# Attention phase: new slot order and PSUM bank assignment for the miscellaneous tensor-engine jobs, with logits computed earlier and jobs placed before the weighing matmul

A Trainium2 kernel in raw Bass, reviewed for correctness before it was run.

## The reference

~~~python
import numpy as np
import jax
import jax.numpy as jnp
def _softmax(x, axis=-1):
    return jax.nn.softmax(x, axis=axis)
def _gelu(x):
    return jax.nn.gelu(x, approximate=True)
def _silu(x):
    return jax.nn.silu(x)
def _sigmoid(x):
    return jax.nn.sigmoid(x)
def _layernorm(x, axis=-1, eps=1e-05):
    m = jnp.mean(x, axis=axis, keepdims=True)
    v = jnp.var(x, axis=axis, keepdims=True)
    return (x - m) / jnp.sqrt(v + eps)
def _scatter_add(tgt, idx, src, axis=0):
    return tgt.at[idx].add(src)
def _segment_sum(src, seg, n):
    return jax.ops.segment_sum(src, seg, n)
kernel_name = 'mk_adaln_ffn_d1_seqx_r4_c89a0a'
def setup_inputs(seed: int=0):
    np.random.seed(seed)
    _w = jnp.asarray
    def _rec_inputs():
        import jax
        import jax.numpy as jnp
        _rk = jax.random.key(seed)
        x = 7.22e-05 + 1 * jax.random.normal(jax.random.fold_in(_rk, 1), (16, 256, 512), jnp.float32)
        _lenS = 256 - jax.random.randint(jax.random.fold_in(_rk, 7), (16,), 0, max(1, 256 // 4) + 1, jnp.int32)
        _lenS2 = 256 - jax.random.randint(jax.random.fold_in(_rk, 8), (16,), 0, max(1, 256 // 4) + 1, jnp.int32)
        cond_2048 = jax.random.bernoulli(jax.random.fold_in(_rk, 11), 0.5063, (16, 512)).astype(jnp.float32)
        return (x, cond_2048)
    x, cond_2048 = _rec_inputs()
    def _L0_cond_setup():
        import jax, jax.numpy as jnp
        import numpy as np
        NH = 8
        NEG = -1e+30
        key = jax.random.key(seed)
        k1, k2, k3, k4 = jax.random.split(key, 4)
        B, D, T = (4, 256, 512)
        x = jax.random.normal(k1, (B, D, T), dtype=jnp.float32)
        mask = jax.random.randint(k2, (B, T), 0, 2).astype(jnp.float32)
        lim = float(np.sqrt(6.0 / (D + D)))
        Wq = jax.random.uniform(k3, (D, D), dtype=jnp.float32, minval=-lim, maxval=lim)
        Wo = jax.random.uniform(k4, (D, D), dtype=jnp.float32, minval=-lim, maxval=lim)
        return {'x': x, 'mask': mask, 'Wq': Wq, 'Wo': Wo}
    _L0_cond_all = _L0_cond_setup()
    _L0_cond_in = {k: v for k, v in _L0_cond_all.items() if k in ('Wq', 'Wo')}
    del _L0_cond_all
    def _L0_ffn_setup():
        import jax, jax.numpy as jnp
        import numpy as np
        B, S, D, I, E, K = (4, 256, 512, 256, 8, 2)
        key = jax.random.key(seed)
        ks = jax.random.split(key, 7)
        def w(k, shape, fan_in):
            return jax.random.normal(k, shape, dtype=jnp.float32) * fan_in ** (-0.5)
        return {'hidden_states': jax.random.normal(ks[0], (B, S, D), dtype=jnp.float32), 'router_w': w(ks[1], (D, E), D), 'gate_up_w': w(ks[2], (E, D, 2 * I), D), 'down_w': w(ks[3], (E, I, D), I), 'shared_gate_w': w(ks[4], (D, I), D), 'shared_up_w': w(ks[5], (D, I), D), 'shared_down_w': w(ks[6], (I, D), I)}
    _L0_ffn_all = _L0_ffn_setup()
    _L0_ffn_in = {k: v for k, v in _L0_ffn_all.items() if k in ('router_w', 'gate_up_w', 'down_w', 'shared_gate_w', 'shared_up_w', 'shared_down_w')}
    del _L0_ffn_all
    return {'x': x, 'cond_2048': cond_2048, 'L0_cond_Wq': _L0_cond_in['Wq'], 'L0_cond_Wo': _L0_cond_in['Wo'], 'L0_ffn_router_w': _L0_ffn_in['router_w'], 'L0_ffn_gate_up_w': _L0_ffn_in['gate_up_w'], 'L0_ffn_down_w': _L0_ffn_in['down_w'], 'L0_ffn_shared_gate_w': _L0_ffn_in['shared_gate_w'], 'L0_ffn_shared_up_w': _L0_ffn_in['shared_up_w'], 'L0_ffn_shared_down_w': _L0_ffn_in['shared_down_w']}
def reference(x, cond_2048, L0_cond_Wq, L0_cond_Wo, L0_ffn_router_w, L0_ffn_gate_up_w, L0_ffn_down_w, L0_ffn_shared_gate_w, L0_ffn_shared_up_w, L0_ffn_shared_down_w):
    import jax
    import jax.numpy as jnp
    def _L0_cond_ref(x, mask, Wq, Wo):
        import jax, jax.numpy as jnp
        import numpy as np
        NH = 8
        NEG = -1e+30
        B, D, T = x.shape
        dk = D // NH
        scale = 1.0 / jnp.sqrt(jnp.asarray(dk, x.dtype))
        xt = jnp.transpose(x, (0, 2, 1))
        q = xt @ Wq.T
        qh = q.reshape(B, T, NH, dk).transpose(0, 2, 1, 3)
        scores = scale * jnp.einsum('bhqd,bhkd->bhqk', qh, qh)
        cmask = mask[:, None, None, :]
        rmask = mask[:, None, :, None]
        logits = (scores * cmask + (1.0 - cmask) * NEG) * rmask
        attn = jax.nn.softmax(logits, axis=-1)
        ctx = jnp.einsum('bhqk,bhkd->bhqd', attn, qh)
        ctx = ctx.transpose(0, 2, 1, 3).reshape(B, T, D)
        out = ctx @ Wo.T
        return jnp.transpose(out, (0, 2, 1))
    def _L0_ffn_ref(hidden_states, router_w, gate_up_w, down_w, shared_gate_w, shared_up_w, shared_down_w):
        import jax, jax.numpy as jnp
        import numpy as np
        B, S, D, I, E, K = (4, 256, 512, 256, 8, 2)
        Bb, Ss, Dd = hidden_states.shape
        x = hidden_states.reshape(-1, Dd)
        T = x.shape[0]
        shared = jax.nn.silu(x @ shared_gate_w) * (x @ shared_up_w) @ shared_down_w
        logits = x @ router_w
        top_val, top_idx = jax.lax.top_k(logits, K)
        probs = jnp.zeros_like(logits).at[jnp.arange(T)[:, None], top_idx].set(jax.nn.sigmoid(top_val))
        xin = probs.T[:, :, None] * x[None]
        gu = jnp.einsum('etd,edf->etf', xin, gate_up_w)
        gate, up = jnp.split(gu, 2, axis=-1)
        h = jax.nn.silu(gate) * up
        expert_out = jnp.einsum('eti,eid->etd', h, down_w)
        combined = shared + expert_out.sum(axis=0)
        return combined.reshape(Bb, Ss, Dd)
    x = x + _L0_ffn_ref(_L0_cond_ref(x, cond_2048, L0_cond_Wq, L0_cond_Wo), L0_ffn_router_w, L0_ffn_gate_up_w, L0_ffn_down_w, L0_ffn_shared_gate_w, L0_ffn_shared_up_w, L0_ffn_shared_down_w)
    return x
_drawn_inputs = setup_inputs
def setup_inputs(seed=0):
    import zlib
    import numpy as np
    out = dict(_drawn_inputs(seed))
    spreads = {}
    factors = {}
    for name, (base, spread) in spreads.items():
        noise = np.random.default_rng([zlib.crc32(name.encode()), seed]).standard_normal(out[name].shape)
        drawn = base * np.exp(spread * noise) if base else spread * noise
        out[name] = jnp.asarray(drawn.astype(out[name].dtype))
    for name, factor in factors.items():
        out[name] = (out[name] * factor).astype(out[name].dtype)
    return out
~~~

## The kernel before

This version passed the check below.

Parts that the change does not touch are left out, as marked.

~~~python
from contextlib import ExitStack
import numpy as np
import concourse.bass as bass
from concourse import mybir
ALU = mybir.AluOpType
ACT = mybir.ActivationFunctionType
AX = mybir.AxisListType
F32 = mybir.dt.float32
F32R = mybir.dt.float32r
I32 = mybir.dt.int32
P = 128
BANK = 512
DK = 32
NEG = -1e30
LOWEST = -3.0e38
FIRST, MIDDLE, LAST = range(3)
MISC = [("k1_0", 0, 0), ("q1_0", 1, 1), ("k1_1", 2, 0), ("prev_ctx1_1", 3, 1), ("q1_1", 4, 0), ("max0_1", 4, 1), ("next_q0", 5, 0),
        ("prev_normed1", 6, 1), ("prev_hid0", 6, 0), ("prev_hid1", 7, 1), ("k1_2", 9, 1),
        ("q1_2", 10, 0), ("prev_hidT0", 10, 1), ("ctx0_0", 11, 0), ("k1_3", 12, 1), ("max1_0", 12, 0),
        ("q1_3", 13, 1), ("prev_hidT1", 14, 0),
        ("k0_0", 16, 0), ("q0_0", 17, 1), ("k0_1", 18, 0), ("ctx0_1", 19, 1), ("q0_1", 20, 0), ("max1_1", 20, 1),
        ("normed0", 22, 1), ("prev_router", 22, 0), ("next_q1", 23, 0), ("k0_2", 25, 1), ("q0_2", 26, 0),
        ("ctx1_0", 27, 0), ("k0_3", 28, 1), ("next_max0_0", 28, 0), ("q0_3", 29, 1)]
MISC_SETUP = [("wqT", 0), ("woT", 1), ("maskT", 0), ("q0", 0)]     + [(f"s0{c}_{h}", i) for h in range(4) for i, c in enumerate("kq")] + [("q1", 0), ("max0", 1)]
MISC_TAIL = [("tail_ctx1", 0), ("tail_normed", 1), ("tail_hid0", 0), ("tail_hid1", 1), ("tail_hidT0", 1),
             ("tail_hidT1", 0), ("tail_router", 1)]
BANK_OF = dict([(m[0], m[-1]) for m in MISC + MISC_SETUP + MISC_TAIL])
def misc_list(kind):
    return [m for m in MISC
            if not (kind == FIRST and m[0].startswith("prev"))
            and not (kind == LAST and (m[0].startswith("next") or m[0][:2] in ("k0", "q0")))]
def in_bank(uses, name):
    return [m[0] for m in uses if m[-1] == BANK_OF[name]]
def misc_count(b, kind, name):
    before = len(in_bank(MISC_SETUP, name))
    if kind != FIRST:
        before = before + len(in_bank(misc_list(FIRST), name)) + len(in_bank(misc_list(MIDDLE), name)) * (b - 1)
    return before + in_bank(misc_list(kind), name).index(name)
def setup_count(name):
    return in_bank(MISC_SETUP, name).index(name)
def tail_count(rows, name):
    return len(in_bank(MISC_SETUP, name)) + len(in_bank(misc_list(FIRST), name)) + len(in_bank(misc_list(LAST), name)) \
        + len(in_bank(misc_list(MIDDLE), name)) * (rows - 2) + in_bank(MISC_TAIL, name).index(name)
def fp32r(value):
    return float((np.float32(value).view(np.uint32) & np.uint32(0xFFFFF000)).view(np.float32))
def build(nc, x, cond, wq, wo, router_w, gate_up_w, down_w, sh_gate_w, sh_up_w, sh_down_w, out, stop_after=9):
    B, D, T = x.shape
    E, _, F2 = gate_up_w.shape
    I = F2 // 2
    KD = D // P
    KT = T // P
    NQ = T // P
    G = D // P
    TOKENS = B * D
    TT = TOKENS // P
    SCALE = float(DK) ** -0.5
    assert T == BANK and KD == G == 2
    ctx = ExitStack()
    with ctx:
        def sb(name, shape, dt=F32):
            return ctx.enter_context(nc.sbuf_tensor(name, shape, dt))
        def sem(name):
            return ctx.enter_context(nc.semaphore(name))
        bank = [ctx.enter_context(nc.psum_tensor(f"bank{i}", [P, BANK], F32)) for i in range(8)]
        hidden = nc.dram_tensor("hidden_dram", [TOKENS, T], F32)
# ... lines 66 to 72 left out
        def sb(name, shape, dt=F32):
            return attention.enter_context(nc.sbuf_tensor(name, shape, dt))
        HPU = 4
        NJ = HPU * NQ
        BIAS_ROWS = 5
        MASK_ONE = 2.0 ** 50
        MASK_NEG = fp32r(NEG / SCALE / BIAS_ROWS / MASK_ONE)
        R_MASK, R_MAX = 3 * DK, 3 * DK + BIAS_ROWS
        K_MAX, K_ALL = R_MAX, R_MAX + 2
# ... lines 82 to 96 left out
        vals = [sb(f"vals{g}", [P, NQ, HPU, 2 * DK]) for g in range(G)]
        row_max = [sb(f"row_max{g}", [P, NJ]) for g in range(G)]
        max_hi = sb("max_hi", [2 * NQ, P], F32R)
        max_lo = sb("max_lo", [2 * NQ, P], F32R)
# ... lines 101 to 111 left out
        max_loaded = [sem(f"max_loaded{g}") for g in range(G)]
        ident_cleared = sem("ident_cleared")
        ident_ready = sem("ident_ready")
        ones_ready = sem("ones_ready")
        written = [sem(f"misc_written{i}") for i in range(2)]
        emptied = [sem(f"misc_emptied{i}") for i in range(2)]
        vals_ready = sem("vals_ready")
        cols_cleared = sem("cols_cleared")
        mask_copied = sem("mask_copied")
        cols_ready = sem("cols_ready")
        qm_ready = sem("qm_ready")
        hi_ready = sem("hi_ready")
        logits_written = sem("logits_written")
        logits_reduced = sem("logits_reduced")
        max_hi_ready = sem("max_hi_ready")
        keys_written = sem("keys_written")
        probs_ready = sem("probs_ready")
        weighed = sem("weighed")
        ctx_copied = sem("ctx_copied")
        inv_ready = sem("inv_ready")
        hidden_stored = sem("hidden_stored")
        pool_waits_passed = sem("pool_waits_passed")
        sp_waits_passed = sem("sp_waits_passed")
        block = attention.enter_context(nc.Block())
        def rows(eng, body):
            body(0, FIRST)
            with eng.Fori(1, B - 1) as b:
                body(b, MIDDLE)
            body(B - 1, LAST)
        def is_int(n, m):
            return isinstance(n, int) and n == m
        def tail(name):
            return tail_count(B, name)
        def four(m):
            return m[:, :].rearrange("p (k c) -> p k c", c=P)
        @block.sync
        def _(sp):
            def load_max(b, g, two, name, count):
                i = BANK_OF[name]
                sp.wait_ge(emptied[i], count + 1)
                for i, part in enumerate((max_hi, max_lo)):
                    dst = q_stack[g][R_MAX + i:R_MAX + i + 1, 2 * two:2 * two + 2, :]
                    sp.dma_start(dst.bitcast(F32).rearrange("o h (q p) -> o (h q) p", p=P), part[:, :].bitcast(F32))\
                        .then_inc(max_loaded[g], 16)
            def store_hidden(b, copied):
                for i in range(2):
                    sp.wait_ge(emptied[i], copied[i])
                    sp.sem_inc(sp_waits_passed, 1)
                sp.dma_start(hidden[bass.ds(b * D, D), :].rearrange("(k p) t -> p k t", p=P), hid[:, :, :])\
                    .then_inc(hidden_stored, 16)
            sp.sem_inc(hidden_stored, 16)
            sp.dma_start(w_nat[:, 0, :, :], wq.rearrange("(m p) d -> p m d", p=P)).then_inc(weights_loaded[0], 16)
            sp.dma_start(x_row[:, :, :], x[0].rearrange("(k p) t -> p k t", p=P)).then_inc(x_loaded, 16)
            sp.dma_start(mask_nat[:, :], cond.rearrange("b (q p) -> (b q) p", p=P)).then_inc(mask_loaded, 16)
            sp.dma_start(w_nat[:, 1, :, :], wo.rearrange("(m p) d -> p m d", p=P)).then_inc(weights_loaded[1], 16)
            sp.dma_start(router_sb[:, :, :], router_w.rearrange("(k p) e -> p k e", p=P)).then_inc(router_loaded, 16)
            load_max(0, 0, 0, "max0", setup_count("max0"))
            for dst, src in zip(shared_in, (sh_gate_w, sh_up_w)):
                sp.dma_start(dst[:, :, :], src.rearrange("(k p) i -> p k i", p=P)).then_inc(shared_loaded, 16)
            sp.dma_start(shared_out[:, :, :], sh_down_w.rearrange("(k p) d -> p k d", p=P)).then_inc(shared_loaded, 16)
            def body(b, kind):
                if kind != LAST:
                    sp.wait_ge(qm_ready, 2 * b + 2)
                    sp.sem_inc(sp_waits_passed, 1)
                    sp.dma_start(x_row[:, :, :], x[bass.ds(b + 1, 1)].rearrange("o (k p) t -> p (o k) t", p=P))\
                        .then_inc(x_loaded, 16)
                load_max(b, 0, 1, "max0_1", misc_count(b, kind, "max0_1"))
                if kind != FIRST:
                    store_hidden(b - 1, [misc_count(b, kind, f"prev_hid{i}") + 1 for i in range(2)])
                load_max(b, 1, 0, "max1_0", misc_count(b, kind, "max1_0"))
                load_max(b, 1, 1, "max1_1", misc_count(b, kind, "max1_1"))
                if kind != LAST:
                    load_max(b + 1, 0, 0, "next_max0_0", misc_count(b, kind, "next_max0_0"))
            rows(sp, body)
            store_hidden(B - 1, [tail(f"tail_hid{i}") + 1 for i in range(2)])
            sp.wait_ge(hidden_stored, 16 * B + 16)
        @block.gpsimd
        def _(pool):
# ... lines 190 to 193 left out
            def split(b, g, name, copied):
# ... lines 195 to 204 left out
                m = mask_now[:, :].unsqueeze(2).unsqueeze(3).broadcast_to([P, NQ, HPU, BIAS_ROWS])
                nc.gpsimd.tensor_scalar(q_cols[g][:, :, :, R_MASK:R_MAX], m, MASK_ONE, None, ALU.mult)\
                    .then_inc(cols_ready, 1)
                nc.gpsimd.tensor_scalar(k_cols[g][:, :, :, R_MASK:R_MAX], m, -MASK_NEG, MASK_NEG, ALU.mult, ALU.add)\
# ... lines 209 to 214 left out
            def values(u, g, steps_before):
                if steps_before is not None:
                    pool.wait_ge(weighed, steps_before)
                    pool.sem_inc(pool_waits_passed, 1)
# ... lines 219 to 222 left out
            split(0, 0, "q0", setup_count("q0") + 1)
            values(0, 0, None)
            split(0, 1, "q1", setup_count("q1") + 1)
            def body(b, kind):
                values(2 * b + 1, 1, None if kind == FIRST else 2 * NJ * b)
                if kind != LAST:
                    split(b + 1, 0, "next_q0", misc_count(b, kind, "next_q0") + 1)
                    values(2 * b + 2, 0, 2 * NJ * b + NJ)
                    split(b + 1, 1, "next_q1", misc_count(b, kind, "next_q1") + 1)
            rows(pool, body)
        @block.tensor
        def _(pe):
# ... lines 235 to 260 left out
            def hidden_half(m, e, copied):
                pe.wait_ge(emptied[BANK_OF["prev_normed1"]], copied)
                for g in range(G):
                    last = nc.tensor.matmul(m[:, :], woT[:, g, e * P:(e + 1) * P], ctxn[:, g, :],
# ... lines 265 to 276 left out
            def use(name, count, f, *args):
# ... lines 278 to 280 left out
                f(misc[i], *args).then_inc(written[i], 1)
            def use_misc(b, kind, slot):
                for name, s, _ in misc_list(kind):
                    if s != slot:
                        continue
                    c = misc_count(b, kind, name)
                    u = 2 * b
                    done = lambda n: misc_count(b, kind, n) + 1
                    job = {
                        "prev_ctx1_1": (turn_ctx, u - 1, 1), "ctx0_0": (turn_ctx, u, 0),
                        "ctx0_1": (turn_ctx, u, 1), "ctx1_0": (turn_ctx, u + 1, 0),
                        "max0_1": (turn_max, u, 0, 1), "max1_0": (turn_max, u + 1, 1, 0),
                        "max1_1": (turn_max, u + 1, 1, 1), "next_max0_0": (turn_max, u + 2, 0, 0),
                        "prev_normed1": (turn_normed, "prev_ctx1_1", "prev_ctx1_1"), "normed0": (turn_normed, "ctx0_1", "ctx0_1"),
                        "next_q0": (project_q, b + 1, 0), "next_q1": (project_q, b + 1, 1)}
                    if name[1] in "01" and name[0] in "qk":
                        h, g = int(name[-1]), int(name[1])
                        j = (turn_cols, u + 1 if g else u + 2, (q_cols if name[0] == "q" else k_cols)[g], h)
                    elif name.startswith("prev_hid") or name == "prev_router":
                        if name == "prev_router":
                            j = (route, [done("prev_hidT0"), done("prev_hidT1")])
                        elif "T" in name:
                            j = (turn_hidden, int(name[-1]), done(f"prev_hid{name[-1]}"))
                        else:
                            j = (hidden_half, int(name[-1]), done("prev_normed1"))
                    else:
                        j = job[name]
                        if j[0] is turn_normed:
                            j = (turn_normed, j[1], done(j[2]))
                    use(name, c, *j)
            def find_logits(u, g, two, i):
                n = 4 * NQ * u + 2 * NQ * two + i
                h, q = 2 * two + i // NQ, i % NQ
                if not (isinstance(n, int) and n < 2):
                    pe.wait_ge(logits_reduced, n - 1)
                nc.tensor.matmul(logit_bank[i % 2][:, :], q_stack[g][0:K_MAX, h, q * P:(q + 1) * P],
                                 k_stack[g][0:K_MAX, h, :], start=True, stop=True).then_inc(logits_written, 1)
            def stack_ready(name, count):
                pe.wait_ge(emptied[BANK_OF[name]], count + 1)
            def head_and_block(j):
                two, k, h = j // (2 * NQ), (j // 2) % NQ, j % 2
                return two, k, 2 * two + h, h
            def find_keys(b, g, j):
                n = NJ * (2 * b + g) + j
                two, k, h, _ = head_and_block(j)
                if j == 2:
                    pe.wait_ge(vals_ready, 2 * b + g + 1)
                if j % (2 * NQ) == 0:
                    pe.wait_ge(max_loaded[g], 64 * b + 32 * (two + 1))
                if not (isinstance(n, int) and n < 2):
                    pe.wait_ge(probs_ready, n - 1)
                nc.tensor.matmul(key_bank[j % 2][:, :], k_stack[g][0:K_ALL, h, k * P:(k + 1) * P],
                                 q_stack[g][0:K_ALL, h, :], start=True, stop=True).then_inc(keys_written, 1)
            def weigh(u, g, j):
                n = NJ * u + j
                two, k, h, half = head_and_block(j)
                pe.wait_ge(probs_ready, n + 1)
                if k == 0 and half == 0:
                    if not (isinstance(u, int) and 2 * u + two < 2):
                        pe.wait_ge(ctx_copied, 2 * u + two - 1)
                nc.tensor.matmul(ctx_bank[two][half * 64:half * 64 + 64, :], vals[g][:, k, h, :],
                                 probsT[j % 4][:, :], start=(k == 0), stop=(k == NQ - 1)).then_inc(weighed, 1)
            pe.wait_ge(ident_ready, 1)
            for i, name in enumerate(("wqT", "woT")):
                pe.wait_ge(weights_loaded[i], 16)
                last = None
                for k in range(KD):
                    for m in range(KD):
                        c = k * D + m * P
                        last = turn(misc[BANK_OF[name]][:, c:c + P], w_nat[:, i, m, k * P:(k + 1) * P])
                last.then_inc(written[BANK_OF[name]], 1)
            pe.wait_ge(mask_loaded, 16)
            use("maskT", setup_count("maskT"), lambda m: turn(m[:, 0:B * NQ], mask_nat[:, :], B * NQ))
            pe.wait_ge(emptied[BANK_OF["wqT"]], 1)
            use("q0", setup_count("q0"), project_q, 0, 0)
            for name, _ in MISC_SETUP:
                if name.startswith("s0"):
                    use(name, setup_count(name), turn_cols, 0, (q_cols if name[2] == "q" else k_cols)[0], int(name[-1]))
                if name == "q1":
                    use(name, setup_count(name), project_q, 0, 1)
            for name, _ in MISC_SETUP:
                if name.startswith("s0"):
                    stack_ready(name, setup_count(name))
            for i in range(2 * NQ):
                find_logits(0, 0, 0, i)
            use("max0", setup_count("max0"), turn_max, 0, 0, 0)
            pe.wait_ge(router_loaded, 16)
            pe.wait_ge(ones_ready, G)
            pe.wait_ge(emptied[BANK_OF["woT"]], setup_count("woT") + 1)
            def body(b, kind):
                for s in range(2 * NJ):
                    g, j = divmod(s, NJ)
                    u = 2 * b + g
                    last_unit = kind == LAST and g == 1
                    if j in (0, 2) and (kind != FIRST or g == 1):
                        h = 2 + j // 2
                        if g == 1:
                            for c in "kq":
                                stack_ready(f"{c}1_{h}", misc_count(b, kind, f"{c}1_{h}"))
                    if j in (8, 10) and not last_unit:
                        h = (j - 8) // 2
                        for c in "kq":
                            name = f"{c}1_{h}" if g == 0 else f"{c}0_{h}"
                            stack_ready(name, misc_count(b, kind, name))
                    def logits(i):
                        if j % 8 < NQ:
                            if j < 8:
                                find_logits(u, g, 1, 2 * j + i)
                            elif not last_unit:
                                find_logits(u + 1, 1 - g, 0, 2 * (j - 8) + i)
                    logits(0)
                    find_keys(b, g, j)
                    logits(1)
                    if kind != FIRST or s >= 2:
                        if j >= 2:
                            weigh(u, g, j - 2)
                        else:
                            weigh(u - 1, 1 - g, j - 2 + NJ)
                    use_misc(b, kind, s)
            rows(pe, body)
            u = 2 * B - 1
            for j in (NJ - 2, NJ - 1):
                weigh(u, 1, j)
            use("tail_ctx1", tail("tail_ctx1"), turn_ctx, u, 1)
            use("tail_normed", tail("tail_normed"), turn_normed, "tail_ctx1", tail("tail_ctx1") + 1)
            for e in range(2):
                use(f"tail_hid{e}", tail(f"tail_hid{e}"), hidden_half, e, tail("tail_normed") + 1)
            for e in range(2):
                use(f"tail_hidT{e}", tail(f"tail_hidT{e}"), turn_hidden, e, tail(f"tail_hid{e}") + 1)
            use("tail_router", tail("tail_router"), route, [tail(f"tail_hidT{e}") + 1 for e in range(2)])
        @block.scalar
        def _(act):
            def empty(name, count, dst, view=lambda m: m[:, :]):
                i = BANK_OF[name]
                act.wait_ge(written[i], count + 1)
                nc.scalar.activation(dst, view(misc[i]), ACT.Copy).then_inc(emptied[i], 1)
            def empty_q(name, count, u):
                if not is_int(u, 0):
                    act.wait_ge(qm_ready, u)
                    act.wait_ge(vals_ready, u)
                empty(name, count, q_nat[:, :, :], four)
            def upper(u, g):
                act.wait_ge(qm_ready, u + 1)
                whole = qm[:, :, :].rearrange("p k (h d) -> p k h d", h=HPU)
                for cols, at in ((q_cols[g], 0), (q_cols[g], 2 * DK), (k_cols[g], 0), (k_cols[g], DK)):
                    nc.scalar.activation(cols[:, :, :, at:at + DK].bitcast(F32R), whole, ACT.Copy)\
                        .then_inc(hi_ready, 1)
            def empty_stack(name, count, stack, h):
                empty(name, count, stack[:, h, :])
            def upper_max(name, count, n):
                i = BANK_OF[name]
                act.wait_ge(written[i], count + 1)
                if not is_int(n, 0):
                    u2, g, two = max_place(n)
# ... lines 435 to 439 left out
            def exp(n, j):
                act.wait_ge(keys_written, n + 1)
                if not (isinstance(n, int) and n < 4):
                    act.wait_ge(weighed, n - 3)
                nc.scalar.activation(probsT[j % 4][:, :], key_bank[j % 2][:, :], ACT.Exp, scale=SCALE)\
                    .then_inc(probs_ready, 1)
            def copy_ctx(u, two):
                act.wait_ge(weighed, NJ * u + 2 * NQ * (two + 1))
                nc.scalar.activation(ctx_raw[two][:, :], ctx_bank[two][:, :], ACT.Copy).then_inc(ctx_copied, 1)
            def empty_misc(b, kind, slot):
                for name, s, _ in misc_list(kind):
                    if s != slot:
                        continue
                    c = misc_count(b, kind, name)
                    if name in ("next_q0", "next_q1"):
                        empty_q(name, c, 2 * b + 2 + int(name[-1]))
                    elif name[0] == "k":
                        empty_stack(name, c, k_stack[int(name[1])], int(name[-1]))
                    elif name == "prev_normed1":
                        empty(name, c, ctxn[:, 1, :])
                    elif name == "normed0":
                        empty(name, c, ctxn[:, 0, :])
                    elif name == "prev_hid0":
                        act.wait_ge(hidden_stored, 16 * b)
                        empty(name, c, hid[:, 0, :])
                    elif name == "prev_hidT0":
                        empty(name, c, hidT[:, 0, :, :], four)
                    elif name == "max0_1":
                        upper_max(name, c, (b, 0, 0))
                    elif name == "max1_0":
                        upper_max(name, c, (b, 0, 1))
                    elif name == "max1_1":
                        upper_max(name, c, (b, 1, 0))
                    elif name == "next_max0_0":
                        upper_max(name, c, (b, 1, 1))
            empty("wqT", 0, wqT[:, :, :], lambda m: m[:, :].rearrange("p (k c) -> p k c", k=KD))
# ... lines 476 to 485 left out
            def body(b, kind):
                for s in range(2 * NJ):
                    g, j = divmod(s, NJ)
                    exp(NJ * (2 * b + g) + j, j)
                    if j == 1 and (kind != FIRST or g == 1):
                        copy_ctx(2 * b + g - 1, 1)
                    if j == 2 * NQ + 1:
                        copy_ctx(2 * b + g, 0)
                    empty_misc(b, kind, s)
                    if j == 7 and kind != LAST:
                        upper(2 * b + 2 + g, g)
            rows(act, body)
# ... lines 498 to 503 left out
        def _(dve):
            def empty(name, count, dst, view=lambda m: m[:, :]):
                i = BANK_OF[name]
                dve.wait_ge(written[i], count + 1)
                nc.vector.tensor_copy(dst, view(misc[i])).then_inc(emptied[i], 1)
            def reduce(u, g, two, i):
                dve.wait_ge(logits_written, 4 * NQ * u + 2 * NQ * two + i + 1)
                c = 2 * NQ * two + i
# ... lines 512 to 529 left out
            def empty_misc(b, kind, slot):
                for name, s, _ in misc_list(kind):
                    if s != slot:
                        continue
                    c = misc_count(b, kind, name)
                    if name[0] == "q":
                        empty(name, c, q_stack[int(name[1])][:, int(name[-1]), :])
                    elif name == "prev_hid1":
                        dve.wait_ge(hidden_stored, 16 * b)
                        empty(name, c, hid[:, 1, :])
                    elif name == "prev_hidT1":
                        empty(name, c, hidT[:, 1, :, :], four)
                    elif name == "prev_router":
                        empty(name, c, logits_all[:, bass.ds((b - 1) * KD, KD), :],
                              lambda m: m[:, 0:KD * E].rearrange("p (k e) -> p k e", k=KD))
                    elif name == "max0_1":
                        lower_max(name, c, 4 * b + 1)
                    elif name == "max1_0":
                        lower_max(name, c, 4 * b + 2)
                    elif name == "max1_1":
                        lower_max(name, c, 4 * b + 3)
                    elif name == "next_max0_0":
                        lower_max(name, c, 4 * b + 4)
                    elif name == "prev_ctx1_1":
                        normalise(name, c, 2 * b - 1, 1)
                    elif name == "ctx0_0":
                        normalise(name, c, 2 * b, 0)
                    elif name == "ctx0_1":
                        normalise(name, c, 2 * b, 1)
                    elif name == "ctx1_0":
                        normalise(name, c, 2 * b + 1, 0)
            for g in range(G):
                nc.vector.memset(k_cols[g][:, :, :, R_MAX:P], 1.0).then_inc(cols_cleared, 1)
                nc.vector.memset(q_cols[g][:, :, :, R_MAX:P], 0.0).then_inc(cols_cleared, 1)
                nc.vector.memset(vals[g][:, :, :, DK:2 * DK], 1.0).then_inc(ones_ready, 1)
            for name, _ in MISC_SETUP:
                if name.startswith("s0q"):
                    empty(name, setup_count(name), q_stack[0][:, int(name[-1]), :])
            for i in range(2 * NQ):
                reduce(0, 0, 0, i)
            lower_max("max0", setup_count("max0"), 0)
            def body(b, kind):
                for s in range(2 * NJ):
                    g, j = divmod(s, NJ)
                    u = 2 * b + g
                    for i in range(2):
                        if j < NQ:
                            reduce(u, g, 1, 2 * j + i)
                        if 8 <= j < 8 + NQ and not (kind == LAST and g == 1):
                            reduce(u + 1, 1 - g, 0, 2 * (j - 8) + i)
                    empty_misc(b, kind, s)
            rows(dve, body)
            normalise("tail_ctx1", tail("tail_ctx1"), 2 * B - 1, 1)
            dve.wait_ge(hidden_stored, 16 * B)
            empty("tail_hid1", tail("tail_hid1"), hid[:, 1, :])
            empty("tail_hidT1", tail("tail_hidT1"), hidT[:, 1, :, :], four)
            empty("tail_router", tail("tail_router"), logits_all[:, (B - 1) * KD:B * KD, :],
                  lambda m: m[:, 0:KD * E].rearrange("p (k e) -> p k e", k=KD))
        attention.close()
        NT = -(-(2 * TOKENS + E * (P - 1)) // (2 * P)) * 2
        KI = I // P
        def sb(name, shape, dt=F32):
            return ctx.enter_context(nc.sbuf_tensor(name, shape, dt))
        gate_up_sb = sb("gate_up_sb", [P, E * KT, F2])
        down_sb = sb("down_sb", [P, E * KI, T])
        experts_loaded = sem("experts_loaded")
        slot_token = sb("slot_token", [P, NT], I32)
        slot_prob = sb("slot_prob", [P, NT])
        tile_expert = sb("tile_expert", [1, NT], I32)
        token_slot = sb("token_slot", [P, 2, TT], I32)
        expert_rows = nc.dram_tensor("expert_rows_dram", [NT * P, T], F32)
        routing = ExitStack()
        ctx.enter_context(routing)
        with routing:
            def rb(name, shape, dt=F32):
                return routing.enter_context(nc.sbuf_tensor(name, shape, dt))
            AT_ONCE = 4
            expert_no = rb("expert_no", [P, TT, E])
            before_e = rb("before_e", [P, E, E])
            tile_no = rb("tile_no", [P, NT])
            place_no = rb("place_no", [P, P])
            token_no = rb("token_no", [P, TT])
            place_i = rb("place_i", [P, P], I32)
            earlier = rb("earlier", [P, P])
            ones = rb("ones", [P, P])
# ... lines 615 to 640 left out
            def rsem(name):
                return routing.enter_context(nc.semaphore(name))
# ... lines 643 to 690 left out
            def _(dve):
# ... lines 692 to 715 left out
                dve.wait_ge(sigm_ready, 1)
                link(v.tensor_scalar(sigm[:, :, :], sigm[:, :, :], 1.0, None, ALU.add))
                link(v.reciprocal(prob[:, :, :], sigm[:, :, :]))
                dve.wait_ge(counted, 1)
# ... lines 720 to 727 left out
                link(v.tensor_tensor(slots[:, :, :], spare[:, :, :],
                                     bank[0][:, 0:TT * E].rearrange("p (t e) -> p t e", e=E), ALU.add))
                link(v.tensor_scalar(rest[:, 0, :], inclusive[:, TT - 1, :], 1.0 / P, None, ALU.mult))
                link(v.tensor_tensor(over[:, :, :], rest[:, 0, :].unsqueeze(2).broadcast_to([P, E, TT]),
                                     tile_no[:, 0:TT].unsqueeze(1).broadcast_to([P, E, TT]), ALU.is_gt))
# ... lines 733 to 748 left out
                link(v.tensor_copy(slot_i[:, :, :], slot_f[:, :, :]))
                v.tensor_scalar(s_tile_i[:, :, :], slot_i[:, :, :], P.bit_length() - 1, None, ALU.logical_shift_right)
                link(v.tensor_scalar(s_place_i[:, :, :], slot_i[:, :, :], P - 1, None, ALU.bitwise_and))
                v.tensor_copy(s_tile[:, :, :], s_tile_i[:, :, :])
                link(v.tensor_copy(s_place[:, :, :], s_place_i[:, :, :]))
                for n in range(2 * TT):
                    c, t = divmod(n, TT)
                    if n >= AT_ONCE:
                        dve.wait_ge(pair_added, n - AT_ONCE + 1)
                    v.tensor_scalar(at_place[n % AT_ONCE][:, :], place_no[:, :], s_place[:, c, t:t + 1], None, ALU.is_equal)
                    v.tensor_scalar(at_tile[n % AT_ONCE][:, 0, :], tile_no[:, :], s_tile[:, c, t:t + 1],
                                    token_no[:, t:t + 1], ALU.is_equal, ALU.mult)
# ... lines 761 to 767 left out
        with experts:
            def eb(name, shape, dt=F32):
                return [experts.enter_context(nc.sbuf_tensor(f"{name}{i}", shape, dt)) for i in range(2)]
            def esem(name):
                return experts.enter_context(nc.semaphore(name))
# ... lines 773 to 804 left out
            def first(n):
                return isinstance(n, int) and n < 2
            def exists(n):
                return not isinstance(n, int) or 0 <= n < NT
            @block3.gpsimd
            def _(pool):
                def step(n, i):
# ... lines 812 to 818 left out
                    pool.sem_inc(pool_waits_passed, 1)
                    nc.gpsimd.indirect_dma_start(rows_in[i][:, :], None, hidden[:, :],
                                                 bass.IndirectOffsetOnAxis(ap=row_no[i][:, 0:1], axis=0))\
                        .then_inc(gathered[i], 16)
                tiles(pool, step)
            @block3.vector
            def _(dve):
                def scale_rows(n, i):
                    dve.wait_ge(gathered[i], 8 * (n - i) + 16)
                    if not first(n):
                        dve.wait_ge(in_turned, n - 1)
                    nc.vector.tensor_scalar(rows_scaled[i][:, :], rows_in[i][:, :], row_prob[i][:, 0:1], None, ALU.mult)\
                        .then_inc(scaled, 1)
                def combine(n, i):
# ... lines 833 to 944 left out
        with shared:
            def fb(name, shape, dt=F32):
                return [shared.enter_context(nc.sbuf_tensor(f"{name}{i}", shape, dt)) for i in range(2)]
            def fsem(name):
                return shared.enter_context(nc.semaphore(name))
# ... lines 950 to 981 left out
            def first_rows(b, n=2):
                return isinstance(b, int) and b < n
            def is_row(b):
                return not isinstance(b, int) or 0 <= b < B
            out_rows = out.rearrange("b d t -> (b d) t")
            @block4.sync
# ... lines 988 to 1009 left out
            def _(act):
                def copy_tokens(b, i):
                    for h in range(2):
                        act.wait_ge(tok_turned, 2 * b + h + 1)
                        if h == 0 and not first_rows(b):
                            act.wait_ge(up_done, b - 1)
                        nc.scalar.activation(tokT[i][:, 2 * h:2 * h + 2, :],
# ... lines 1017 to 1083 left out
            def _(pool):
                def step(b, i):
                    if not is_row(b):
                        return
                    for h in range(KD):
# ... lines 1089 to 1096 left out
                        for c in range(2):
                            nc.gpsimd.indirect_dma_start(expert_row[c][h][:, :], None, expert_rows[:, :],
                                                         bass.IndirectOffsetOnAxis(ap=slot_no[c][h][:, 0:1], axis=0))\
                                .then_inc(row_gathered[h], 16)
# ... lines 1101 to 1134 left out
_INS = ["x", "cond_2048", "L0_cond_Wq", "L0_cond_Wo", "L0_ffn_router_w", "L0_ffn_gate_up_w", "L0_ffn_down_w",
        "L0_ffn_shared_gate_w", "L0_ffn_shared_up_w", "L0_ffn_shared_down_w"]
def kernel(**inputs):
# ... lines 1138 to 1142 left out
    for name in _INS:
        a = np.ascontiguousarray(inputs[name])
        arrays[f"in_{name}"] = a
        args.append(nc.dram_tensor(f"in_{name}", a.shape, mybir.dt.from_np(a.dtype), kind="ExternalInput").ap())
    shape = inputs["x"].shape
    args.append(nc.dram_tensor("out_0", shape, F32, kind="ExternalOutput").ap())
# ... lines 1149 to 1152 left out
~~~

## The change

The change re-times the software pipeline of the attention phase. Logits for each head pair start earlier: the first two of a unit's second pair now run in the last slot of the previous unit, so each row-max job can run one slot sooner. The miscellaneous jobs are spread again over the two shared PSUM banks to follow the new slots. Within a slot the tensor engine issues the miscellaneous job before the weighing matmul, so that the emptying engines get their input sooner.

~~~diff
--- before.py
+++ after.py
@@ -13,15 +13,15 @@
 DK = 32
 NEG = -1e30
 LOWEST = -3.0e38
 FIRST, MIDDLE, LAST = range(3)
-MISC = [("k1_0", 0, 0), ("q1_0", 1, 1), ("k1_1", 2, 0), ("prev_ctx1_1", 3, 1), ("q1_1", 4, 0), ("max0_1", 4, 1), ("next_q0", 5, 0),
-        ("prev_normed1", 6, 1), ("prev_hid0", 6, 0), ("prev_hid1", 7, 1), ("k1_2", 9, 1),
-        ("q1_2", 10, 0), ("prev_hidT0", 10, 1), ("ctx0_0", 11, 0), ("k1_3", 12, 1), ("max1_0", 12, 0),
-        ("q1_3", 13, 1), ("prev_hidT1", 14, 0),
-        ("k0_0", 16, 0), ("q0_0", 17, 1), ("k0_1", 18, 0), ("ctx0_1", 19, 1), ("q0_1", 20, 0), ("max1_1", 20, 1),
-        ("normed0", 22, 1), ("prev_router", 22, 0), ("next_q1", 23, 0), ("k0_2", 25, 1), ("q0_2", 26, 0),
-        ("ctx1_0", 27, 0), ("k0_3", 28, 1), ("next_max0_0", 28, 0), ("q0_3", 29, 1)]
+MISC = [("k1_0", 0, 0), ("q1_0", 1, 1), ("k1_1", 2, 0), ("max0_1", 3, 1), ("q1_1", 4, 0), ("prev_ctx1_1", 4, 1),
+        ("next_q0", 5, 0), ("prev_normed1", 6, 1), ("prev_hid0", 7, 0), ("prev_hid1", 8, 1), ("k1_2", 9, 0),
+        ("q1_2", 10, 1), ("prev_hidT0", 10, 0), ("max1_0", 11, 1), ("k1_3", 12, 0), ("ctx0_0", 12, 1),
+        ("q1_3", 13, 0), ("prev_hidT1", 14, 1),
+        ("k0_0", 16, 0), ("q0_0", 17, 1), ("k0_1", 18, 0), ("max1_1", 19, 1), ("q0_1", 20, 0), ("ctx0_1", 20, 1),
+        ("prev_router", 22, 0), ("normed0", 22, 1), ("next_q1", 23, 0), ("k0_2", 25, 1), ("q0_2", 26, 0),
+        ("next_max0_0", 27, 1), ("k0_3", 28, 0), ("ctx1_0", 28, 1), ("q0_3", 29, 0)]
 MISC_SETUP = [("wqT", 0), ("woT", 1), ("maskT", 0), ("q0", 0)]     + [(f"s0{c}_{h}", i) for h in range(4) for i, c in enumerate("kq")] + [("q1", 0), ("max0", 1)]
 MISC_TAIL = [("tail_ctx1", 0), ("tail_normed", 1), ("tail_hid0", 0), ("tail_hid1", 1), ("tail_hidT0", 1),
              ("tail_hidT1", 0), ("tail_router", 1)]
 BANK_OF = dict([(m[0], m[-1]) for m in MISC + MISC_SETUP + MISC_TAIL])
@@ -143,8 +143,16 @@
         def tail(name):
             return tail_count(B, name)
         def four(m):
             return m[:, :].rearrange("p (k c) -> p k c", c=P)
+        def logits_at(j):
+            if j < 3:
+                return 0, 1, 2 * j + 2
+            if 7 <= j < 11:
+                return 1, 0, 2 * (j - 7)
+            if j == NJ - 1:
+                return 1, 1, 0
+            return None
         @block.sync
         def _(sp):
             def load_max(b, g, two, name, count):
                 i = BANK_OF[name]
@@ -363,41 +371,37 @@
                     stack_ready(name, setup_count(name))
             for i in range(2 * NQ):
                 find_logits(0, 0, 0, i)
             use("max0", setup_count("max0"), turn_max, 0, 0, 0)
+            for i in range(2):
+                find_logits(0, 0, 1, i)
             pe.wait_ge(router_loaded, 16)
             pe.wait_ge(ones_ready, G)
             pe.wait_ge(emptied[BANK_OF["woT"]], setup_count("woT") + 1)
             def body(b, kind):
                 for s in range(2 * NJ):
                     g, j = divmod(s, NJ)
                     u = 2 * b + g
                     last_unit = kind == LAST and g == 1
-                    if j in (0, 2) and (kind != FIRST or g == 1):
-                        h = 2 + j // 2
-                        if g == 1:
+                    if j in (7, NJ - 1) and not last_unit:
+                        for h in (0, 1) if j == 7 else (2, 3):
                             for c in "kq":
-                                stack_ready(f"{c}1_{h}", misc_count(b, kind, f"{c}1_{h}"))
-                    if j in (8, 10) and not last_unit:
-                        h = (j - 8) // 2
-                        for c in "kq":
-                            name = f"{c}1_{h}" if g == 0 else f"{c}0_{h}"
-                            stack_ready(name, misc_count(b, kind, name))
+                                name = f"{c}{1 - g}_{h}"
+                                stack_ready(name, misc_count(b, kind, name))
                     def logits(i):
-                        if j % 8 < NQ:
-                            if j < 8:
-                                find_logits(u, g, 1, 2 * j + i)
-                            elif not last_unit:
-                                find_logits(u + 1, 1 - g, 0, 2 * (j - 8) + i)
+                        found = logits_at(j)
+                        if found and not (last_unit and found[0]):
+                            du, two, n = found
+                            find_logits(u + du, g ^ du, two, n + i)
                     logits(0)
                     find_keys(b, g, j)
                     logits(1)
+                    use_misc(b, kind, s)
                     if kind != FIRST or s >= 2:
                         if j >= 2:
                             weigh(u, g, j - 2)
                         else:
                             weigh(u - 1, 1 - g, j - 2 + NJ)
-                    use_misc(b, kind, s)
             rows(pe, body)
             u = 2 * B - 1
             for j in (NJ - 2, NJ - 1):
                 weigh(u, 1, j)
@@ -567,17 +571,18 @@
                     empty(name, setup_count(name), q_stack[0][:, int(name[-1]), :])
             for i in range(2 * NQ):
                 reduce(0, 0, 0, i)
             lower_max("max0", setup_count("max0"), 0)
+            for i in range(2):
+                reduce(0, 0, 1, i)
             def body(b, kind):
                 for s in range(2 * NJ):
                     g, j = divmod(s, NJ)
                     u = 2 * b + g
-                    for i in range(2):
-                        if j < NQ:
-                            reduce(u, g, 1, 2 * j + i)
-                        if 8 <= j < 8 + NQ and not (kind == LAST and g == 1):
-                            reduce(u + 1, 1 - g, 0, 2 * (j - 8) + i)
+                    found = logits_at(j)
+                    if found and not (kind == LAST and g == 1 and found[0]):
+                        for i in range(2):
+                            reduce(u + found[0], g ^ found[0], found[1], found[2] + i)
                     empty_misc(b, kind, s)
             rows(dve, body)
             normalise("tail_ctx1", tail("tail_ctx1"), 2 * B - 1, 1)
             dve.wait_ge(hidden_stored, 16 * B)
~~~

## The check

The check is the build for the chip, then a run in the instruction-level simulator with its race detector on. The run must end, and the outputs must be finite and agree with the reference within bounds. The ways it can end:

A. it passes
B. a data race: two accesses to the same memory (SBUF, PSUM or DRAM) that nothing orders, a PSUM bank conflict among them
C. a semaphore race: a wait that different increments can meet, or an increment or clear that is not ordered with a wait and can change what the wait sees
D. deadlock or hang: instructions wait on each other for ever, whether the build finds the cycle, the simulator stops, or the run times out
E. NaN or inf turns up in an output or on the way
F. wrong values: finite, but they differ from the reference by more than the check allows
G. a read of memory that was never written or still holds another tile's data, or an access out of bounds
H. the build refuses the kernel: no space, an operand or instruction that the hardware rules do not allow, or a check of the builder such as low-precision accumulation
I. the chip stops the program with an error

## The review, before the run

**Logits order.** `logits_at` gives this unit's second pair i=2..7 at j=0..2. It gives the next unit's first pair i=0..7 at j=7..10, and that unit's second pair i=0,1 at j=15. Setup adds unit 0's i=0,1. So n runs without gaps, and PE and DVE share the order. `logits_reduced` and `logits_written` stay consistent.

**Stack readiness.** At j=7 PE waits for heads 0,1 (slots 0,1,2,4 or 16,17,18,20). At j=15 it waits for heads 2,3 (9,10,12,13 or 25,26,28,29). All are written and emptied earlier. The last unit is skipped. Unit 0 is covered by the setup waits. Safe.

**Row max.** The max jobs at slots 3, 11, 19 and 27 each follow their last logits by one slot. The order of `load_max` is unchanged, and `find_keys` still waits on `max_loaded`. Safe.

**Misc before weigh.** A job in slot s waits on ACT work no later than slot s. `exp` there needs the weigh issued at slot s-2. `turn_ctx` jobs (4, 12, 20, 28) follow `copy_ctx` (1, 9, 17, 25). No cycle.

**Buffer reuse.** `ctx_raw`, `ctxn`, `hid`, `hidT` and the stacks are rewritten only after a `written` increment that follows the last PE read. Safe.

**Banks.** The list stays sorted by slot, so per-bank counts match issue order. `store_hidden` uses `emptied[i]` for `prev_hid{i}`, still banks 0 and 1. `hidden_half` uses `BANK_OF["prev_normed1"]`, bank 1, equal to `tail_normed`. `turn_normed` receives a name, so its bank follows the count.

**Least trusted: `route`.** It gets only counts: `(route, [done("prev_hidT0"), done("prev_hidT1")])` in rows and `route, [tail(f"tail_hidT{e}") + 1 ...]` in the tail. Its body is not shown, but it must choose the `emptied` semaphores by a fixed rule. Before, `prev_hidT0`/`prev_hidT1` used banks 1/0, and so did `tail_hidT0`/`tail_hidT1`. The change moves the row jobs to banks 0/1 and leaves `MISC_TAIL` at 1/0. One fixed rule cannot serve both callers.

Counts with B=16:
- Setup uses: 8 in bank 0, 6 in bank 1.
- FIRST: 14 and 12. MIDDLE: 17 and 16. LAST: 9 and 13.
- Before the tail, bank 0 has 8+14+14·17+9 = 269 uses and bank 1 has 6+12+14·16+13 = 255.
- Tail bank 0: `tail_ctx1` 269, `tail_hid0` 270, `tail_hidT1` 271.
- Tail bank 1: `tail_normed` 255, `tail_hid1` 256, `tail_hidT0` 257, `tail_router` 258.

If `route` looks up `BANK_OF["prev_hidT{e}"]`, as `hidden_half` does with its name, every row is right. The tail then waits for `emptied[0] >= 258` and `emptied[1] >= 272`. Before the router job bank 1 can reach only 258, so PE waits for ever. DVE then waits for ever on `tail_router`.

If `route` fixes banks 1/0, the tail is right and the rows drift, because bank 0 gains 17 uses per row against 16 in bank 1. At b=3, `done("prev_hidT0")` is 8+14+34+6+1 = 63. Before `prev_router`, bank 1 has had only 6+12+32+12 = 62 uses, since `normed0` comes after it. PE hangs in that case too.

In the rows before the hang, no race appears under either rule. Under the second, at b=1 the router's own bank wait covers `hidT[:, 0]`, and `emptied[1] >= 29` covers `hidT[:, 1]` (27).

**Numerics, shapes, space.** Operands and tiles are unchanged.

Chances: A 6%, B 2%, C 3%, D 84%, E 1%, F 2%, G 1%, H 1%, I 0%.

Forecast: D

## The result

The version deadlocked.

~~~text
DeadlockException: Deadlock detected!
simulate(): machine quiescent with 22 timeline(s) still parked — deadlock:
  core 0 I-1806: parked on DeviceAcquire { device: Engine { engine: PE, component: WAIT_STAGE }, role: OTHER, parts: DeviceParts { mask: 65535, mode: 0 } }
  core 0 I-1806: parked on SemWait { wait: SyncWait { sync_type: semaphore, id: 114, ant_name: Some("misc_emptied1"), wait_mode: sem_ge_imm, wait_value: Some(272), wait_reg: None }, receive_overhead_ns: 29 }
  core 0 I-1807: parked on DeviceAcquire { device: Engine { engine: PE, component: WAIT_STAGE }, role: OTHER, parts: DeviceParts { mask: 65535, mode: 0 } }
  core 0 I-1808: parked on DeviceAcquire { device: Engine { engine: PE, component: WAIT_STAGE }, role: OTHER, parts: DeviceParts { mask: 65535, mode: 0 } }
  core 0 I-1809: parked on DeviceAcquire { device: Engine { engine: PE, component: WAIT_STAGE }, role: OTHER, parts: DeviceParts { mask: 65535, mode: 0 } }
  core 0 I-2936: parked on SemWait { wait: SyncWait { sync_type: semaphore, id: 112, ant_name: Some("misc_written1"), wait_mode: sem_ge_imm, wait_value: Some(259), wait_reg: None }, receive_overhead_ns: 7 }
  core 0 I-2939: parked on DeviceAcquire { device: Engine { engine: PE, component: WAIT_STAGE }, role: OTHER, parts: DeviceParts { mask: 65535, mode: 0 } }
  core 0 I-2941: parked on DeviceAcquire { device: Engine { engine: DVE, component: WAIT_STAGE }, role: OTHER, parts: DeviceParts { mask: 65535, mode: 0 } }
  core 0 I-2943: parked on SemWait { wait: SyncWait { sync_type: semaphore, id: 97, ant_name: Some("barrier_Pool_Activation_PE_DVE_SP_release"), wait_mode: sem_ge_imm, wait_value: Some(1), wait_reg: None }, receive_overhead_ns: 4 }
  core 0 I-2949: parked on SemWait { wait: SyncWait { sync_type: semaphore, id: 97, ant_name: Some("barrier_Pool_Activation_PE_DVE_SP_release"), wait_mode: sem_ge_imm, wait_value: Some(1), wait_reg: None }, receive_overhead_ns: 0 }
  core 0 I-2951: parked on SemWait { wait: SyncWait { sync_type: semaphore, id: 96, ant_name: Some("barrier_Pool_Activation_PE_DVE_SP_gather"), wait_mode: sem_ge_imm, wait_value: Some(4), wait_reg: None }, receive_overhead_ns: 8 }
  Core 0: DVE waits for PE, PE waits for DVE.
  The program has branches, so an instruction said to be still to come may never run.
  Core 0: DVE is stuck at I-2936 (TensorCopy, kernel.py:512): misc_written1 (Sem112) is 258 and must be >= 259. PE I-1809 (Matmult, kernel.py:282) would add 1, but comes 3 instructions after I-1806, where PE is stuck.
[cut]
~~~

## The repair

A later version passed the same check. Against the failing version:

~~~diff
--- before.py
+++ after.py
@@ -16,20 +16,20 @@
 FIRST, MIDDLE, LAST = range(3)
 MISC = [("k1_0", 0, 0), ("q1_0", 1, 1), ("k1_1", 2, 0), ("max0_1", 3, 1), ("q1_1", 4, 0), ("prev_ctx1_1", 4, 1),
         ("next_q0", 5, 0), ("prev_normed1", 6, 1), ("prev_hid0", 7, 0), ("prev_hid1", 8, 1), ("k1_2", 9, 0),
         ("q1_2", 10, 1), ("prev_hidT0", 10, 0), ("max1_0", 11, 1), ("k1_3", 12, 0), ("ctx0_0", 12, 1),
         ("q1_3", 13, 0), ("prev_hidT1", 14, 1),
         ("k0_0", 16, 0), ("q0_0", 17, 1), ("k0_1", 18, 0), ("max1_1", 19, 1), ("q0_1", 20, 0), ("ctx0_1", 20, 1),
         ("prev_router", 22, 0), ("normed0", 22, 1), ("next_q1", 23, 0), ("k0_2", 25, 1), ("q0_2", 26, 0),
         ("next_max0_0", 27, 1), ("k0_3", 28, 0), ("ctx1_0", 28, 1), ("q0_3", 29, 0)]
 MISC_SETUP = [("wqT", 0), ("woT", 1), ("maskT", 0), ("q0", 0)]     + [(f"s0{c}_{h}", i) for h in range(4) for i, c in enumerate("kq")] + [("q1", 0), ("max0", 1)]
-MISC_TAIL = [("tail_ctx1", 0), ("tail_normed", 1), ("tail_hid0", 0), ("tail_hid1", 1), ("tail_hidT0", 1),
-             ("tail_hidT1", 0), ("tail_router", 1)]
+MISC_TAIL = [("tail_ctx1", 0), ("tail_normed", 1), ("tail_hid0", 0), ("tail_hid1", 1), ("tail_hidT0", 0),
+             ("tail_hidT1", 1), ("tail_router", 0)]
 BANK_OF = dict([(m[0], m[-1]) for m in MISC + MISC_SETUP + MISC_TAIL])
 def misc_list(kind):
     return [m for m in MISC
             if not (kind == FIRST and m[0].startswith("prev"))
             and not (kind == LAST and (m[0].startswith("next") or m[0][:2] in ("k0", "q0")))]
 def in_bank(uses, name):
     return [m[0] for m in uses if m[-1] == BANK_OF[name]]
 def misc_count(b, kind, name):
     before = len(in_bank(MISC_SETUP, name))
@@ -377,22 +377,21 @@
             pe.wait_ge(router_loaded, 16)
             pe.wait_ge(ones_ready, G)
             pe.wait_ge(emptied[BANK_OF["woT"]], setup_count("woT") + 1)
             def body(b, kind):
                 for s in range(2 * NJ):
                     g, j = divmod(s, NJ)
                     u = 2 * b + g
                     last_unit = kind == LAST and g == 1
                     if j in (7, NJ - 1) and not last_unit:
-                        for h in (0, 1) if j == 7 else (2, 3):
-                            for c in "kq":
-                                name = f"{c}{1 - g}_{h}"
-                                stack_ready(name, misc_count(b, kind, name))
+                        stacks = [f"{c}{1 - g}_{h}" for h in ((0, 1) if j == 7 else (2, 3)) for c in "kq"]
+                        for name in {BANK_OF[m]: m for m in stacks}.values():
+                            stack_ready(name, misc_count(b, kind, name))
                     def logits(i):
                         found = logits_at(j)
                         if found and not (last_unit and found[0]):
                             du, two, n = found
                             find_logits(u + du, g ^ du, two, n + i)
                     logits(0)
                     find_keys(b, g, j)
                     logits(1)
                     use_misc(b, kind, s)
~~~

## Which parts matter

Each of these was run through the same check:

- only the part of the repair at lines 25 to 26 (from `MISC_TAIL = [("tail_ctx1", 0), ("tail_normed", 1), ("tail_hid0", 0), (`) of the failing version: passed the check
- only the part of the repair at lines 386 to 389 (from `for h in (0, 1) if j == 7 else (2, 3):`) of the failing version: deadlocked, as before

## Why

**The fault.** The change gave the row jobs new banks and left the tail list alone. `("prev_hidT0", 10, 0)` and `("prev_hidT1", 14, 1)` replaced banks 1 and 0. `MISC_TAIL` still held `("tail_hidT0", 1)`, `("tail_hidT1", 0)`.

One function, `route`, serves both callers and receives, besides its output bank, only counts. The tail call passes `[tail(f"tail_hidT{e}") + 1 for e in range(2)]`. Those counts come from the banks of the `tail_hidT` names, but `route` picks the semaphore itself. Before the change both lists agreed on 1/0; after it they did not.

**The numbers, with B = 16.**
- Before the tail, bank 0 has 8 + 14 + 14·17 + 9 = 269 uses. Bank 1 has 6 + 12 + 14·16 + 13 = 255.
- In the tail, bank 0 takes `tail_ctx1` (269), `tail_hid0` (270) and `tail_hidT1` (271).
- Bank 1 takes `tail_normed` (255), `tail_hid1` (256), `tail_hidT0` (257) and `tail_router` (258).

The counts handed to `route` are therefore 258 for half 0 and 272 for half 1. With row banks 0 and 1, PE waits for `misc_emptied0` ≥ 258 and `misc_emptied1` ≥ 272. The first is met well before the tail, so it guards nothing there. The second is the printed wait of I-1806.

**The order of the hang.** On PE, I-1806 comes three instructions before I-1809, the matmul that would add 1 to `misc_written1`. On DVE, the tail copies run `tail_hid1`, `tail_hidT1`, `tail_router`. I-2936 is the last of them and needs `misc_written1` ≥ 259, which stands at 258.

So PE waits for empties of bank 1, and DVE waits for PE's later matmul. Bank 1 has only that one use left, so even a finished router job would bring `misc_emptied1` to 259, not 272. PE's wait is the root, and DVE's follows from it.

**The rule inside `route`.** Its body is left out, but the runs narrow it down.
- Fixed banks 1/0 would have waited on `misc_emptied0` for 272, and the message shows `misc_emptied1`.
- Fixed banks 0/1 would have stalled the earlier version at b = 2. There the count for `prev_hidT1` is 48, while bank 1 had seen 47 uses before `prev_router`. That version passed.
- A lookup by the row names, `prev_hidT0` and `prev_hidT1`, fits every run.

**The repair.** The change to `MISC_TAIL` passes alone, so it is the cure. `tail_hidT0` becomes use 271 of bank 0 and `tail_hidT1` becomes use 257 of bank 1. The waits become `misc_emptied0` ≥ 272 and `misc_emptied1` ≥ 258, each counting the copy it was meant for. This restores the ordering and does not merely quiet the checker.

The same line moves `tail_router` to bank 0. By the counts above it could have stayed in bank 1, but that was not run separately.

The rewrite of the `stack_ready` loop has nothing to do with the fault: alone it deadlocked as before. It keeps only the last name per bank, whose higher count covers the earlier ones.

**Not settled.** The text of `route` was not shown. By the counts, letting it take the semaphore from the same names as its counts would also remove the unreachable wait; that was not run.

## On a chip

The fault would hang a chip too: the code leaves one more increment of `misc_emptied1` against a wait that needs fourteen. The Trainium skill's "Debugging Trainium Hangs" page lists unsatisfiable semaphore waits among the usual causes of a kernel hang, one that ends when the execute times out.

## The review in hindsight

The review named the cause and the letter. The deciding step was to notice that `route` "gets only counts" while `MISC_TAIL` stayed "at 1/0" and the row jobs moved to 0/1. It then computed both waits with real numbers, and its first case is the message: `misc_emptied1` at 272, with DVE left waiting on `tail_router`.

It kept two rules open for the hidden body and showed that each one hangs. That was sound, since the earlier version fits both of them. The message then picks the first: under fixed banks 1/0 PE would have stopped at b = 3, and the wait for 272 would have been on `misc_emptied0`.

Its judgement that the stack waits at j = 7 and j = 15 are safe also held: the run with the `MISC_TAIL` edit alone kept those waits and passed. It noted the wait `emptied[0] >= 258` without saying that it is already met before the tail. That wait therefore no longer ordered the copy of `hidT[:, 0]` before the router job. `tail_hidT0` and `tail_router` share bank 1, so the router's own bank wait, in a part left out, may order that copy instead; no run shows a race there.

## What to carry to other kernels

When a schedule table assigns jobs to banks or semaphores, look for every helper shared by a loop body and its epilogue. Check that the count and the semaphore it waits on come from the same table entry. After jobs move between banks in one table, recount the other with real numbers, because a count taken in one bank and waited for in another can be unreachable or already met. Compare each wait value with the total number of increments its semaphore will ever receive.
